# A change to a kernel

A Trainium2 kernel in Tile for eight cores. Each change is traced through the code before it is run; then its result is given, and at the end why.

## The inputs

From the reference program:

~~~python
kernel_name = 'mk_adj_resnorm_d4_adj_r2_09accc'
~~~

The reference program's inputs, by name, type and shape, before any split over the cores:

~~~text
x: bfloat16 [16, 512, 128]
adj: bfloat16 [512, 512]
L0_gnn_node_vec1: bfloat16 [512, 10]
L0_gnn_node_vec2: bfloat16 [10, 512]
L0_gnn_W: bfloat16 [896, 128]
L0_gnn_b: bfloat16 [128]
L1_gnn_W1: bfloat16 [256, 128]
L1_gnn_b1: bfloat16 [256]
L1_gnn_g1: bfloat16 [256]
L1_gnn_be1: bfloat16 [256]
L1_gnn_W2: bfloat16 [128, 256]
L1_gnn_b2: bfloat16 [128]
L1_gnn_g2: bfloat16 [128]
L1_gnn_be2: bfloat16 [128]
L2_gnn_Wg0: bfloat16 [128, 128]
L2_gnn_bg0: bfloat16 [128]
L2_gnn_Wg1: bfloat16 [128, 128]
L2_gnn_bg1: bfloat16 [128]
L2_gnn_Wih: bfloat16 [4, 512, 128]
L2_gnn_Whh: bfloat16 [4, 512, 128]
L2_gnn_bih: bfloat16 [4, 512]
L2_gnn_bhh: bfloat16 [4, 512]
L3_gnn_alpha_train: bfloat16 [512]
L3_gnn_w: bfloat16 [128, 128]
L3_gnn_d: bfloat16 [128]
L3_gnn_fc_in_w: bfloat16 [128, 128]
L3_gnn_fc_in_b: bfloat16 [128]
~~~

## The kernel

This version passes the check below. Parts that the changes do not touch are left out, as marked.

~~~python
import math
from contextlib import ExitStack
from concourse import mybir
BF = mybir.dt.bfloat16
F32 = mybir.dt.float32
I32 = mybir.dt.int32
ALU = mybir.AluOpType
ACTF = mybir.ActivationFunctionType
AX = mybir.AxisListType
def input_shard_spec():
    return {"x": (("core_a", "core_b", "hbm"), None, None)}
def kernel(tc, ins, outs):
    nc = tc.nc
    out = outs[0]
    GROUPS = [list(range(8))]
    DT = 1.0 / 8.0
    EPS = 1e-5
    S128 = math.sqrt(128.0)
    V, A, P, TE = nc.vector, nc.scalar, nc.gpsimd, nc.tensor
    mm = nc.tensor.matmul
    GATE = [2, 0, 1, 3]
    with ExitStack() as es:
        sb = es.enter_context(tc.sbuf_pool(name="sb", bufs=1))
        wk = es.enter_context(tc.sbuf_pool(name="wk", bufs=2))
        pp = es.enter_context(tc.psum_pool(name="pp", bufs=1))
        es.enter_context(tc.manual_schedule())
        cnt = [0]
        def T(shape, dt, name):
            return sb.tile(shape, dt, name=name)
        def PS(bank, shape=(128, 512), dt=F32):
            cnt[0] += 1
            return pp.tile(list(shape), dt, name="ps%d" % cnt[0], offset=2048 * bank)
# ... lines 33 to 38 left out
        W2n = T([128, 256], BF, "W2n")
        Wg0 = T([128, 128], BF, "Wg0")
        Wg1 = T([128, 128], BF, "Wg1")
        Wihn = T([128, 4, 4, 128], BF, "Wihn")
        Whhn = T([128, 3, 4, 128], BF, "Whhn")
        w3 = T([128, 128], BF, "w3")
        fc = T([128, 128], BF, "fc")
        alp = T([128, 4], BF, "alp")
        b8 = T([128, 4, 128], BF, "b8")
        cols = T([128, 12], BF, "cols")
        adjv = ins["adj"].rearrange("(p t) m -> p t m", t=4)
# ... lines 50 to 54 left out
        nc.scalar.dma_start(out=W0[:], in_=ins["L0_gnn_W"].rearrange("(k d) o -> d k o", d=128))
        A.preload_act_table_set("natural_log_exp_and_others")
        idn = T([128, 128], BF, "idn")
        ones = T([128, 128], BF, "ones")
        nones = T([128, 1], BF, "nones")
        E4 = T([128, 4, 512], BF, "E4")
        onesw = T([128, 512], BF, "onesw")
        V.memset(idn[:], 0.0)
        V.memset(onesw[:], 1.0)
        V.memset(ones[:], 1.0)
        V.memset(E4[:], 0.0)
        V.memset(nones[:], -1.0)
        V.memset(b8[:], 0.0)
        P.affine_select(out=idn[:], in_=idn[:], compare_op=ALU.not_equal, fill=1.0, base=0,
                        pattern=[[-1, 128]], channel_multiplier=1)
        Cm = T([128, 128], BF, "Cm")
        P.tensor_scalar(Cm[:], idn[:], -1.0 / 128.0, None, ALU.add)
        P.affine_select(out=E4[:], in_=E4[:], compare_op=ALU.not_equal, fill=1.0, base=0,
                        pattern=[[1, 4], [-1, 512]], channel_multiplier=4)
        def col(name, j, n=1):
            nc.sync.dma_start(out=cols[:, j:j + n], in_=ins[name][:].rearrange("(c p) -> p c", p=128))
# ... lines 76 to 95 left out
        b0c, g1c, be1c, g2c, be2c = cols[:, 0:1], cols[:, 1:3], cols[:, 3:5], cols[:, 5:6], cols[:, 6:7]
        bg0c, bg1c, d3c, fcbc = cols[:, 7:8], cols[:, 8:9], cols[:, 9:10], cols[:, 10:11]
        def bc(ap, n=128):
            return ap.to_broadcast([128, n])
        def rep4(ap, k=4):
            return ap.unsqueeze(1).to_broadcast([ap.shape[0], k, 128])
        def rb(ap):
            return ap.unsqueeze(2).to_broadcast([128, ap.shape[1], 128])
        WihT = T([128, 4, 4, 128], BF, "WihT")
        WhhT = T([128, 3, 4, 128], BF, "WhhT")
# ... lines 106 to 112 left out
        Q = T([128, 9, 128], F32, "Q")
# ... lines 114 to 116 left out
        S = T([128, 8, 128], F32, "S")
        Fb = T([128, 9, 128], F32, "Fb")
        G = T([128, 9, 128], BF, "G")
        bin9 = T([128, 9], F32, "bin9")
        bef = T([128, 9, 128], F32, "bef")
        bet = T([128, 9, 128], BF, "bet")
        ind = T([128, 4, 256], BF, "ind")
        icol = T([128, 4], BF, "icol")
        Dg0 = T([128, 128], BF, "Dg0")
        ale = T([128, 4], F32, "ale")
        alcb = T([128, 4], BF, "alcb")
        PT = T([128, 4, 512], BF, "PT")
        tmpP = T([128, 4, 512], BF, "tmpP")
        CB = [float(math.comb(8, a)) for a in range(9)]
        def f_tr(W, D, q, bank, eng):
            p = PS(bank, (128, 4, 128), BF)
            for s in range(4):
                TE.transpose(p[:, s, :], W[:, q, GATE[s], :], idn[:])
            return lambda e=eng: e(out=D[:, q], in_=p[:])
        def f_c0():
            P.tensor_copy(out=idf[:], in_=idn[:])
            P.tensor_scalar(idc[:], idf[:], 1.0 - DT, None, ALU.mult)
            P.tensor_scalar(Q[:, 0, :], idf[:], -1.0 / 128.0, None, ALU.add)
            P.tensor_scalar(S[:, 7, :], Q[:, 0, :], DT, None, ALU.mult)
            for a in range(9):
                P.memset(bin9[:, a:a + 1], CB[a])
        def f_m2():
            p = PS(2, (128, 128))
            mm(p[:], lhsT=wTf[:, 1, :], rhs=wTf[:, 0, :], start=True, stop=True)
            V.scalar_tensor_tensor(out=M1[:], in0=p[:], scalar=DT, in1=idc[:], op0=ALU.mult, op1=ALU.add)
        def f_a():
            p = PS(3, (128, 2, 128))
            mm(p[:, 0, :], lhsT=M1[:], rhs=Q[:, 0, :], start=True, stop=True, skip_group_check=True)
            mm(p[:, 1, :], lhsT=M1[:], rhs=M1[:], start=True, stop=True, skip_group_check=True)
            A.copy(out=Q[:, 1, :], in_=p[:, 0, :])
            A.copy(out=M2[:], in_=p[:, 1, :])
        def f_b():
            p = PS(0, (128, 3, 128))
            mm(p[:, 0:2, :], lhsT=M2[:], rhs=Q[:, 0:2, :], start=True, stop=True, skip_group_check=True)
            mm(p[:, 2, :], lhsT=M2[:], rhs=M2[:], start=True, stop=True, skip_group_check=True)
            A.copy(out=Q[:, 2:4, :], in_=p[:, 0:2, :])
            A.copy(out=M4[:], in_=p[:, 2, :])
        def f_c():
            p = PS(0, (128, 4, 128))
            mm(p[:], lhsT=M4[:], rhs=Q[:, 0:4, :], start=True, stop=True)
            return lambda: A.copy(out=Q[:, 4:8, :], in_=p[:])
        def f_d():
            p = PS(6, (128, 128))
            mm(p[:], lhsT=M4[:], rhs=Q[:, 4, :], start=True, stop=True)
            return lambda: V.tensor_copy(out=Q[:, 8, :], in_=p[:])
        def f_S(a, bank):
            p = PS(bank, (128, 128))
            mm(p[:], lhsT=ImM[:], rhs=S[:, a, :], start=True, stop=True)
            def ev():
                V.scalar_tensor_tensor(out=S[:, a - 1, :], in0=Q[:, 8 - a, :], scalar=DT * CB[a], in1=p[:],
                                       op0=ALU.mult, op1=ALU.add)
                if a == 1:
                    P.tensor_add(out=S[:, 0, :], in0=S[:, 0, :], in1=Q[:, 0, :])
            return ev
        def f_F(i, bank):
            p = PS(bank, (128, 3, 128))
            mm(p[:], lhsT=fcf[:], rhs=Q[:, 3 * i:3 * i + 3, :], start=True, stop=True)
            return lambda eng: eng(out=Fb[:, 3 * i:3 * i + 3, :], in_=p[:])
        def f_G(a):
            if a == 8:
                P.tensor_copy(out=G[:, 8, :], in_=Fb[:, 0, :])
            else:
                P.tensor_scalar(Fb[:, 8 - a, :], Fb[:, 8 - a, :], CB[a], None, ALU.mult)
                P.tensor_add(out=G[:, a, :], in0=Fb[:, 8 - a, :], in1=S[:, a, :])
        betc = T([128, 9], BF, "betc")
        Qb = T([128, 9, 128], BF, "Qb")
        def f_B0(bank):
            p = PS(bank, (128, 9))
            for k in range(9):
                mm(p[:, k:k + 1], lhsT=Qb[:, k, :], rhs=fcbc, start=True, stop=True, skip_group_check=True)
            return lambda: V.tensor_mul(out=betc[:], in0=p[:], in1=bin9[:])
        def f_B(i, bank, eng):
            p = PS(bank, (128, 3, 128))
            for j in range(3):
                mm(p[:, j, :], lhsT=bc(betc[:, 3 * i + j:3 * i + j + 1]), rhs=idn[:], start=True, stop=True,
                   skip_group_check=True)
            eng(out=bet[:, 3 * i:3 * i + 3, :], in_=p[:])
        def f_al():
            V.tensor_scalar(ale[:], ale[:], 1.0, None, ALU.add)
            V.reciprocal(ale[:], ale[:])
            V.tensor_scalar(alcb[:], ale[:], 0.5 * DT, None, ALU.mult)
        def f_ind():
            P.tensor_add(out=icol[:], in0=idn[:, 0:4], in1=idn[:, 4:8])
            for s in range(4):
                P.tensor_copy(out=ind[:, s, :], in_=bc(icol[:, GATE[s]:GATE[s] + 1], 256))
            P.tensor_mul(out=Dg0[:], in0=idn[:], in1=bc(bg0c))
        def f_PT(u):
            P.tensor_sub(out=tmpP[:, u, :], in0=AT[:, u, :], in1=E4[:, u, :])
            P.tensor_mul(out=PT[:, u, :], in0=tmpP[:, u, :], in1=al_bc[:])
        def warm(bank, n, w=512):
            p = PS(bank)
            for _ in range(n):
                mm(p[:, 0:w], lhsT=onesw[:, 0:128], rhs=onesw[:, 0:w], start=True, stop=True)
# ... lines 215 to 220 left out
        V.tensor_copy(out=nv1T[:], in_=p[0:10])
# ... lines 222 to 233 left out
        def expo(t):
            e = wk.tile([128, 512], BF, name="e")
            A.activation(e[:], zs[t][:], ACTF.Exp, bias=nmx[:, t:t + 1], accum_out=ssum[:, t:t + 1])
        AT = T([128, 4, 512], BF, "AT")
        pA = [PS(b, (128, 4, 128), BF) for b in (5, 6, 7, 0)]
        for t in range(4):
            for u in range(4):
                TE.transpose(pA[u][:, t, :], A_sb[:, t, u::4], idn[:])
        def evA(eng, u):
            eng(out=AT[:, u, :].rearrange("q (p t) -> q t p", t=4), in_=pA[u][:])
        expo(0)
# ... lines 245 to 256 left out
        A.copy(out=xT[:, 0, :].rearrange("q (p t) -> q t p", t=4), in_=p[:, 0])
        pxT = p
        def bcast(cl, name, bank, eng):
            p = PS(bank)
            for t in range(4):
# ... lines 262 to 268 left out
        P.tensor_add(out=wt[:, 0, :], in0=W0[:, 0, :], in1=idn[:])
        P.tensor_add(out=wt[:, 1:3, :], in0=W0[:, 1:3, :], in1=W0[:, 3:5, :])
        P.tensor_copy(out=wt[:, 3:5, :], in_=W0[:, 5:7, :])
# ... lines 272 to 276 left out
        V.tensor_reduce(out=wm[:], in_=wt[:], op=ALU.add, axis=AX.X)
        V.tensor_scalar(wm[:], wm[:], -1.0 / 128.0, None, ALU.mult)
        Wc = T([128, 5, 128], BF, "Wc")
        P.tensor_tensor(out=Wc[:], in0=wt[:], in1=rb(wm[:]), op=ALU.add)
        AE = T([128, 4, 512], BF, "AE")
# ... lines 282 to 286 left out
        V.tensor_mul(out=a4[:], in0=ssum[:], in1=rs[:])
        V.tensor_copy(out=xT[:, 1, :].rearrange("q (p t) -> q t p", t=4), in_=pxT[:, 1])
        s_bc = T([128, 512], BF, "s_bc")
# ... lines 290 to 292 left out
        A.copy(out=s_bc[:], in_=p[:])
# ... lines 294 to 309 left out
        A.copy(out=wTf[:, 0, :], in_=p_m1[:])
# ... lines 311 to 325 left out
        def l0mm(b, ks):
            for k in ks:
                for t in range(4):
                    src = xT[:, b, t::4] if k == 0 else scl[:, k - 1, b, t::4]
                    mm(pl0[b][:, t, :], lhsT=src, rhs=Wc[:, k, :], start=False, stop=(t == 3 and k == 4),
                       skip_group_check=True)
# ... lines 332 to 336 left out
        AH = T([128, 4, 512], BF, "AH")
        for u in (2, 3):
            P.tensor_mul(out=AH[:, u, :], in0=AE[:, u, :], in1=di_bc[:])
        V.tensor_mul(out=AH[:, 0:2, :], in0=AE[:, 0:2, :], in1=di_bc[:].unsqueeze(1).to_broadcast([128, 2, 512]))
        f_m2()
        P.tensor_sub(out=ImM[:], in0=idf[:], in1=M1[:])
        P.tensor_copy(out=fcf[:], in_=fc[:])
        P.tensor_copy(out=fcbf[:], in_=fcbc)
# ... lines 345 to 350 left out
        def sumsq(p, n, eng, name):
            if eng is A:
                ss = T([128, n], F32, "ss" + name)
                for t in range(n):
                    j2 = wk.tile([128, 128], BF, name="j2a")
                    A.activation(j2[:], p[:, t, :], ACTF.Square, accum_out=ss[:, t:t + 1])
                return ss[:], 1.0 / 128.0
            st = T([128, n, 6], F32, "st" + name)
            mv = T([128, n, 2], F32, "mv" + name)
            for t in range(n):
                V.bn_stats(out=st[:, t, :], in_=p[:, t, :])
            for t in range(n):
                V.bn_aggr(out=mv[:, t, :], in_=st[:, t, :])
            return mv[:, :, 1], 1.0
        def rstd_act(r, ss, scale, n, name):
            l = wk.tile([128, n], F32, name="ln" + name)
            A.activation(l[:], ss, ACTF.Ln, scale=scale, bias=EPS)
            A.activation(r, l[:], ACTF.Exp, scale=-0.5)
        r0 = [T([128, 4], F32, "rl0_%d" % b) for b in range(2)]
        rd0 = [T([128, 4], F32, "rdl0_%d" % b) for b in range(2)]
        ss = [sumsq(pl0[0], 4, A, "l0"), sumsq(pl0[1], 4, V, "l0")]
# ... lines 372 to 375 left out
        A.copy(out=W12T[:], in_=pW12[:])
# ... lines 377 to 385 left out
        st1 = T([128, 2, 2, 6], F32, "st1")
        def agg1(b, us):
            for u in us:
                mm(pag[b][:], lhsT=x1d[:, b, u, :], rhs=AH[:, u, :], start=(u == 0), stop=(u == 3))
        def w1mm(b):
            for c in range(2):
                p = PS(3 + 2 * b + c)
                mm(p[:], lhsT=W12T[:, c, :], rhs=agT[:, b, :], start=True, stop=True)
                V.bn_stats(out=st1[:, c, b, :], in_=p[:])
                h1p[b, c] = p
# ... lines 396 to 398 left out
        A.copy(out=agT[:, 0, :], in_=pag[0][:])
# ... lines 400 to 402 left out
        A.copy(out=agT[:, 1, :], in_=pag[1][:])
        evS = f_S(7, 1)
# ... lines 405 to 408 left out
        def send(snd, n, name):
            rcv = T([128, 8, n, 3], F32, name)
            with tc.collective(replica_groups=GROUPS, shared_outs=[rcv[:]], sems=1) as cc:
                inc = cc.remote_dma_broadcast_einops(rcv[:].rearrange("p r c k -> p r (c k)"),
                                                     snd[:].rearrange("p c k -> p (c k)"),
                                                     remote_sem=cc.sems[0], repeat="R p f -> S p R f")
                cc.wait_inc(cc.sems[0], inc, acquire=[rcv[:]])
            return rcv
        def bn_scale(rcv, n, gam, bet, name, mid):
            mv = T([128, n, 2], F32, name + "mv")
            for c in range(n):
                V.bn_aggr(out=mv[:, c, :], in_=rcv[:, :, c, :])
            mid()
            rstd = T([128, n], F32, name + "r")
            l = T([128, n], F32, name + "l")
            A.activation(l[:], mv[:, :, 1], ACTF.Ln, bias=EPS)
            A.activation(rstd[:], l[:], ACTF.Exp, scale=-0.5)
            sc = T([128, n], F32, name + "sc")
            nsc = T([128, n], F32, name + "nsc")
            sh = T([128, n], F32, name + "sh")
            V.scalar_tensor_tensor(out=nsc[:], in0=rstd[:], scalar=-1.0, in1=gam, op0=ALU.mult, op1=ALU.mult)
            V.tensor_mul(out=sc[:], in0=rstd[:], in1=gam)
            for c in range(n):
                V.scalar_tensor_tensor(out=sh[:, c:c + 1], in0=mv[:, c, 0:1], scalar=nsc[:, c:c + 1],
                                       in1=bet[:, c:c + 1], op0=ALU.mult, op1=ALU.add)
            return sc, sh
        rcv1 = send(snd1, 2, "rcv1")
        evS()
        f_al()
        evt0 = f_tr(Wihn, WihT, 0, 2, A.copy)
        evt1 = f_tr(Wihn, WihT, 1, 7, A.copy)
        evt0()
        f_b()
        evt1()
        evt = f_tr(Wihn, WihT, 2, 0, V.tensor_copy)
        evS = f_S(6, 7)
        al_bc, al_ev = bcast(alcb, "al_bc", 2, None)
        def mid1():
            evt()
            evS()
        sc1, sh1 = bn_scale(rcv1, 2, g1c, be1c, "e1", mid1)
        fc_ev = f_c()
        oT = T([128, 2, 512], BF, "oT")
# ... lines 452 to 455 left out
        for b in range(2):
            A.activation(hh[:, b, 0, :], h1p[b, 0][:], ACTF.Relu, bias=sh1[:, 0:1], scale=sc1[:, 0:1])
            V.tensor_scalar(hl[:, b, :], h1p[b, 1][:], sc1[:, 1:2], sh1[:, 1:2], ALU.mult, ALU.add)
            V.tensor_scalar(hh[:, b, 1, :], hl[:, b, :], 0.0, None, ALU.max)
            for c in range(2):
                mm(po[b][:], lhsT=W12T[:, 2 + c, :], rhs=hh[:, b, c, :], start=(c == 0), stop=(c == 1))
        al_ev(A.copy)
        fc_ev()
        evS = f_S(5, 0)
        for b in range(2):
            V.bn_stats(out=st2[:, b, :], in_=po[b][:])
            A.copy(out=oT[:, b, :], in_=po[b][:])
        V.bn_aggr(out=snd2[:, 0, 1:3], in_=st2[:])
        rcv2 = send(snd2, 1, "rcv2")
        evS()
        px2 = [PS(3, (128, 4, 128)), PS(4, (128, 4, 128))]
        for b in range(2):
            mm(px2[b][:], lhsT=idn[:], rhs=x1[:, b], start=True, stop=False, skip_group_check=True)
        f_tr(Whhn, WhhT, 0, 5, V.tensor_copy)()
        evS = f_S(4, 0)
        evd = f_d()
        ev0 = f_F(0, 1)
        ev1 = f_F(1, 7)
        warm(6, 2)
        sc2, sh2 = bn_scale(rcv2, 1, g2c, be2c, "e2", evS)
        ev0(A.copy)
        ev1(A.copy)
        SC = T([128, 128], BF, "SC")
        DC = T([128, 128], BF, "DC")
        V.tensor_scalar(SC[:], Cm[:], sc2[:, 0:1], None, ALU.mult)
        V.tensor_scalar(DC[:], Cm[:], sh2[:, 0:1], None, ALU.mult)
        evd()
        evS = f_S(3, 5)
        evS()
        P.tensor_copy(out=Qb[:], in_=Q[:])
        x2 = T([128, 2, 4, 128], BF, "x2")
        for b in range(2):
            for t in range(4):
                mm(px2[b][:, t, :], lhsT=oT[:, b, t::4], rhs=SC[:], start=False, stop=False, skip_group_check=True)
            mm(px2[b][:], lhsT=ones[:], rhs=rep4(DC[:]), start=False, stop=True, skip_group_check=True)
        rx = [T([128, 4], F32, "rx2_%d" % b) for b in range(2)]
        warm(0, 2)
        evS = f_S(2, 5)
        ev2 = f_F(2, 1)
        evB0 = f_B0(2)
        ssx = [sumsq(px2[0], 4, A, "x2"), sumsq(px2[1], 4, V, "x2")]
        for b in range(2):
            rstd_act(rx[b][:], *ssx[b], 4, "x2%d" % b)
            V.tensor_tensor(out=x2[:, b], in0=px2[b][:], in1=rb(rx[b][:]), op=ALU.mult)
        ev2(A.copy)
        evS()
        evB0()
        hT = T([128, 2, 512], BF, "hT")
        ag = T([128, 2, 512], BF, "ag")
        h1 = T([128, 2, 512], BF, "h1")
        gr = T([128, 2, 4, 128], BF, "gr")
        pa = [PS(7), PS(1)]
        for b in range(2):
            for u in range(4):
                mm(pa[b][:], lhsT=x2[:, b, u, :], rhs=AT[:, u, :], start=(u == 0), stop=(u == 3))
            (A.copy if b == 0 else V.tensor_copy)(out=ag[:, b, :], in_=pa[b][:])
        pb = [PS(5), PS(6)]
        for b in range(2):
            mm(pb[b][:], lhsT=Dg0[:], rhs=s_bc[:], start=True, stop=False)
            mm(pb[b][:], lhsT=Wg0[:], rhs=ag[:, b, :], start=False, stop=True)
            A.activation(h1[:, b, :], pb[b][:], ACTF.Relu)
        f_S(1, 0)()
        pc = [PS(3, (128, 4, 128)), PS(4, (128, 4, 128))]
        for b in range(2):
            mm(pc[b][:], lhsT=bc(bg1c), rhs=rep4(idn[:]), start=True, stop=False, skip_group_check=True)
            for t in range(4):
                mm(pc[b][:, t, :], lhsT=h1[:, b, t::4], rhs=Wg1[:], start=False, stop=(t == 3), skip_group_check=True)
            (A.copy if b == 0 else V.tensor_copy)(out=gr[:, b], in_=pc[b][:])
        A.preload_act_table_set("sigmoid_and_others")
        HB = T([128, 2, 512], BF, "HB")
        units = []
        for b in range(2):
            us = []
            for half in range(2):
                sl = slice(256 * half, 256 * half + 256)
                us.append(dict(q=0, k=0, n=256, x=hT[:, b, sl], dst=HB[:, b, sl], last=True))
            for q, n, e in ((1, 256, 512), (2, 170, 510), (3, 128, 512)):
                for k in range(q + 1):
                    us.append(dict(q=q, k=k, n=n, x=HB[:, b, k:e:q + 1], dst=HB[:, b, q:e:q + 1], last=(k == q)))
            units.append(us)
        NU = len(units[0])
        def pre(b, i):
            if i >= NU:
                return
            u = units[b][i]
            n, q, k = u["n"], u["q"], u["k"]
            if q == 0:
                g = PS(2 * ((2 * i + b) % 3), (128, 4, 256))
            elif q < 3:
                g = PS(2 * (2 * b + i % 2), (128, 4, 256))
            else:
                g = PS(2 * b + i % 2, (128, 4, 128))
            u["g"] = g
            s = 3 if k == 0 else 2
            for lo, hi in ((0, 4),) if q == 3 else ((0, 2), (s, 4)):
                mm(g[:, lo:hi, 0:n], lhsT=b8[:, q, :], rhs=ind[:, lo:hi, 0:n], start=True, stop=False,
                   skip_group_check=True)
            if k > 0:
                for j in range(4):
                    mm(g[:, j, 0:n], lhsT=WihT[:, q, j, :], rhs=u["x"], start=False, stop=False, skip_group_check=True)
        def rec(b, i):
            u = units[b][i]
            g, n, q, k = u["g"], u["n"], u["q"], u["k"]
            for j in ((0, 1, 2, 3) if k else (0, 1, 3)):
                if k:
                    mm(g[:, j, 0:n], lhsT=WhhT[:, q - 1, j, :], rhs=units[b][i - 1]["h"], start=False,
                       stop=True, skip_group_check=True)
                else:
                    mm(g[:, j, 0:n], lhsT=WihT[:, q, j, :], rhs=u["x"], start=False, stop=True, skip_group_check=True)
        def gates(b, i):
            u = units[b][i]
            g, n, k = u["g"], u["n"], u["k"]
            gt = wk.tile([128, 256], BF, name="gt%d" % b)
            sg = wk.tile([128, 3, 256], BF, name="sg%d" % b)
            u["sg"] = sg
            A.activation(gt[:, 0:n], g[:, 0, 0:n], ACTF.Tanh)
            e = 3 if k else 2
            A.activation(sg[:, 0:e - 1, 0:n], g[:, 1:e, 0:n], ACTF.Sigmoid)
            c = wk.tile([128, 256], BF, name="c%d" % b)
            u["c"] = c
            if k:
                fcv = wk.tile([128, 256], BF, name="fc%d" % b)
                V.tensor_mul(out=c[:, 0:n], in0=sg[:, 0, 0:n], in1=gt[:, 0:n])
                V.tensor_mul(out=fcv[:, 0:n], in0=sg[:, 1, 0:n], in1=units[b][i - 1]["c"][:, 0:n])
                V.tensor_add(out=c[:, 0:n], in0=c[:, 0:n], in1=fcv[:, 0:n])
            else:
                V.tensor_mul(out=c[:, 0:n], in0=sg[:, 0, 0:n], in1=gt[:, 0:n])
        def outp(b, i, part=None):
            u = units[b][i]
            g, n = u["g"], u["n"]
            sg = u["sg"]
            if part != 1:
                A.activation(sg[:, 2, 0:n], g[:, 3, 0:n], ACTF.Sigmoid)
            if part == 0:
                return
            tcn = wk.tile([128, 256], BF, name="tc%d" % b)
            A.activation(tcn[:, 0:n], u["c"][:, 0:n], ACTF.Tanh)
            if u["last"]:
                V.tensor_mul(out=u["dst"], in0=sg[:, 2, 0:n], in1=tcn[:, 0:n])
            else:
                h = wk.tile([128, 256], BF, name="h%d" % b)
                V.tensor_mul(out=h[:, 0:n], in0=sg[:, 2, 0:n], in1=tcn[:, 0:n])
                u["h"] = h[:, 0:n]
        x3 = T([128, 2, 4, 128], BF, "x3")
        x3T = T([128, 2, 4, 128], BF, "x3T")
        mh = T([128, 8], F32, "mh")
        P.memset(mh[:], -0.5)
        st3 = T([128, 2, 4, 6], F32, "st3")
        mv3 = T([128, 2, 4, 2], F32, "mv3")
        ve3 = T([128, 2, 4], F32, "ve3")
        r3 = T([128, 2, 4], F32, "r3")
        p3 = {}
        def l_mm(b, ts, bank):
            p3[b, ts] = PS(bank, (128, len(ts), 128))
            for i, t in enumerate(ts):
                p = p3[b, ts][:, i, :]
                mm(p, lhsT=idn[:], rhs=x2[:, b, t, :], start=(i == 0), stop=False, skip_group_check=True)
                mm(p, lhsT=HB[:, b, t::4], rhs=Cm[:], start=False, stop=(i == len(ts) - 1), skip_group_check=True)
        def l_st(b, ts, t):
            V.bn_stats(out=st3[:, b, t, :], in_=p3[b, ts][:, t - ts[0], :])
        def l_ag(b, t):
            V.bn_aggr(out=mv3[:, b, t, :], in_=st3[:, b, t, :])
        def l_no(b, ts, t):
            V.tensor_scalar(x3[:, b, t, :], p3[b, ts][:, t - ts[0], :], r3[:, b, t:t + 1], None, ALU.mult)
        def l_tr(b, ts, bank, eng):
            p = PS(bank, (128, len(ts), 128), BF)
            for i, t in enumerate(ts):
                TE.transpose(p[:, i, :], x3[:, b, t, :], idn[:])
            eng(out=x3T[:, b, ts[0]:ts[-1] + 1, :], in_=p[:])
        T012, T3 = (0, 1, 2), (3,)
        VC = V.tensor_copy
        def fl(i, pos):
            if pos == 0:
                if i == 7:
                    l_mm(0, T012, 6)
                    l_mm(1, T012, 7)
                elif i == 8:
                    l_st(1, T012, 0)
                elif i == 10:
                    l_no(0, T012, 2)
                    l_no(1, T012, 0)
            else:
                if i == 7:
                    for t in T012:
                        l_st(0, T012, t)
                    f_B(0, 5, VC)
                elif i == 8:
                    l_st(1, T012, 1)
                    l_st(1, T012, 2)
                    for b in range(2):
                        for t in T012:
                            l_ag(b, t)
                    P.tensor_scalar(ve3[:, :, 0:3], mv3[:, :, 0:3, 1], EPS, None, ALU.add)
                    P.tensor_tensor(out=r3[:, :, 0:3], in0=ve3[:, :, 0:3],
                                    in1=mh[:, 0:6].rearrange("p (b t) -> p b t", b=2), op=ALU.pow)
                    f_B(1, 5, VC)
                elif i == 9:
                    l_no(0, T012, 0)
                    l_no(0, T012, 1)
                    f_B(2, 5, VC)
        for u in range(4):
            f_PT(u)
        for a in range(8, -1, -1):
            f_G(a)
        pre(0, 0)
        pre(0, 1)
        pre(1, 0)
        pe = [PS(6), PS(7)]
        for b in range(2):
            for u in range(4):
                mm(pe[b][:], lhsT=gr[:, b, u, :], rhs=AT[:, u, :], start=(u == 0), stop=(u == 3))
            if b == 0:
                A.activation(hT[:, b, :], pe[b][:], ACTF.Relu)
            else:
                V.tensor_scalar(hT[:, b, :], pe[b][:], 0.0, None, ALU.max)
        order = [(0, 0), (0, 1), (1, 0), (1, 1)]
        for b, i in order[:3]:
            rec(b, i)
        e1 = f_tr(Wihn, WihT, 3, 6, VC)
        e2 = f_tr(Whhn, WhhT, 1, 7, VC)
        for j, (b, i) in enumerate(order):
            gates(b, i)
            outp(b, i, part=0)
            if j == 0:
                e1()
                pre(1, 1)
                rec(1, 1)
                e3 = f_tr(Whhn, WhhT, 2, 6, VC)
                warm(7, 5)
            if j == 1:
                e2()
            if j > 0:
                outp(*order[j - 1], part=1)
            if j == 2:
                e3()
                pre(0, 2)
            if j == 3:
                rec(0, 2)
        outp(1, 1, part=1)
        pre(1, 2)
        for i in range(2, NU):
            if i > 2:
                rec(0, i)
            gates(0, i)
            rec(1, i)
            gates(1, i)
            pre(0, i + 1)
            pre(1, i + 1)
            fl(i, 0)
            outp(0, i)
            outp(1, i)
            fl(i, 1)
        A.preload_act_table_set("natural_log_exp_and_others")
        l_tr(0, T012, 6, VC)
        l_mm(0, T3, 4)
        l_mm(1, T3, 5)
        warm(3, 3)
        l_st(0, T3, 3)
        l_st(1, T3, 3)
        l_ag(0, 3)
        l_ag(1, 3)
        l_no(1, T012, 1)
        l_no(1, T012, 2)
        A.activation(ve3[:, :, 3], mv3[:, :, 3, 1], ACTF.Ln, bias=EPS)
        A.activation(r3[:, :, 3], ve3[:, :, 3], ACTF.Exp, scale=-0.5)
        l_no(0, T3, 3)
        l_no(1, T3, 3)
        l_tr(1, T012, 7, A.copy)
        l_tr(0, T3, 6, A.copy)
        l_tr(1, T3, 7, A.copy)
        fin = T([128, 2, 4, 128], BF, "fin")
        every = T([128, 8, 2, 4, 128], BF, "every")
        outv = out.rearrange("(r b) (p t) d -> b p r t d", b=2, t=4)
        for b in range(2):
            Zp = None
            for a in range(8, -1, -1):
                base = 4 * b + 2 * (a % 2)
                ps = [PS(base + h, (128, 2, 128)) for h in range(2)]
                def tl(t):
                    return ps[t // 2][:, t % 2, :]
                for t in range(4):
                    mm(tl(t), lhsT=x3T[:, b, t, :], rhs=G[:, a, :], start=(t % 2 == 0), stop=(a == 8),
                       skip_group_check=True)
                if a < 8:
                    order = [(u, t) for u in (0, 1) for t in range(3)]
                    order += [(u, t) for u in (2, 3) for t in range(2)]
                    order += [(u, 2) for u in (2, 3)] + [(u, 3) for u in range(4)]
                    for u, t in order:
                        mm(tl(t), lhsT=PT[:, u, t::4], rhs=Zp[:, u, :], start=False, stop=(u == 3),
                           skip_group_check=True)
                Z = wk.tile([128, 4, 128], BF if a > 0 else F32, name="Z%d" % (a > 0))
                for h in range(2):
                    V.tensor_tensor(out=Z[:, 2 * h:2 * h + 2, :], in0=ps[h][:], in1=rep4(bet[:, 8 - a, :], 2), op=ALU.add)
                Zp = Z
            sf = T([128, 4], F32, "sf%d" % b)
            rf = T([128, 4], F32, "rf%d" % b)
            for t in range(4):
                j2 = wk.tile([128, 128], BF, name="j3%d" % (t % 2))
                if t < 2:
                    A.activation(j2[:], Zp[:, t, :], ACTF.Square, accum_out=sf[:, t:t + 1])
                else:
                    V.scalar_tensor_tensor(out=j2[:], in0=Zp[:, t, :], scalar=1.0, in1=Zp[:, t, :], op0=ALU.mult,
                                           op1=ALU.mult, accum_out=sf[:, t:t + 1])
            rstd_act(rf[:], sf[:], 1.0 / 128.0, 4, "f")
            for t in range(4):
                if t < 2:
                    V.tensor_scalar(fin[:, b, t, :], Zp[:, t, :], rf[:, t:t + 1], None, ALU.mult)
                else:
                    A.mul(fin[:, b, t, :], Zp[:, t, :], rf[:, t:t + 1])
            with tc.collective(replica_groups=GROUPS, shared_outs=[every[:, :, b]], sems=1) as cc:
                inc = cc.remote_dma_broadcast_einops(every[:, :, b].rearrange("p r t d -> p r (t d)"),
                                                     fin[:, b].rearrange("p t d -> p (t d)"),
                                                     remote_sem=cc.sems[0], repeat="R p f -> S p R f")
                cc.wait_inc(cc.sems[0], inc, acquire=[every[:, :, b]])
            for hf in range(2):
                rr = slice(4 * hf, 4 * hf + 4)
                (nc.sync if hf == 0 or b == 0 else nc.scalar).dma_start(out=outv[b][:, rr], in_=every[:, rr, b])
~~~

## The check

Each version is built for the chip and then run in the instruction-level simulator with its race detector on. The run must end, and the outputs must be finite and agree with the reference within bounds. A version can fail by a data race, a semaphore race, a deadlock, NaN or inf, wrong values, a read of memory that it has not written, or a refusal by the build. The simulator fills memory that was never written with NaN and refuses most reads of bytes that still belong to an earlier tile. Tile gives a tile its slot at its first write; tiles of one tag take their slots in the order in which the code first writes them, while other ready work may be reordered; a deadlock over slots is found when the kernel is built.

## Change 1, to the kernel above

~~~diff
--- before.py
+++ after.py
@@ -18,7 +18,7 @@
     S128 = math.sqrt(128.0)
     V, A, P, TE = nc.vector, nc.scalar, nc.gpsimd, nc.tensor
     mm = nc.tensor.matmul
-    GATE = [2, 0, 1, 3]
+    GATE = [0, 1, 2, 3]
     with ExitStack() as es:
         sb = es.enter_context(tc.sbuf_pool(name="sb", bufs=1))
         wk = es.enter_context(tc.sbuf_pool(name="wk", bufs=2))
@@ -476,8 +476,11 @@
         evd = f_d()
         ev0 = f_F(0, 1)
         ev1 = f_F(1, 7)
-        warm(6, 2)
-        sc2, sh2 = bn_scale(rcv2, 1, g2c, be2c, "e2", evS)
+        evt = f_tr(Wihn, WihT, 3, 2, V.tensor_copy)
+        def mid2():
+            evS()
+            evt()
+        sc2, sh2 = bn_scale(rcv2, 1, g2c, be2c, "e2", mid2)
         ev0(A.copy)
         ev1(A.copy)
         SC = T([128, 128], BF, "SC")
@@ -494,8 +497,9 @@
                 mm(px2[b][:, t, :], lhsT=oT[:, b, t::4], rhs=SC[:], start=False, stop=False, skip_group_check=True)
             mm(px2[b][:], lhsT=ones[:], rhs=rep4(DC[:]), start=False, stop=True, skip_group_check=True)
         rx = [T([128, 4], F32, "rx2_%d" % b) for b in range(2)]
-        warm(0, 2)
         evS = f_S(2, 5)
+        evt1 = f_tr(Whhn, WhhT, 1, 0, V.tensor_copy)
+        evt2 = f_tr(Whhn, WhhT, 2, 7, V.tensor_copy)
         ev2 = f_F(2, 1)
         evB0 = f_B0(2)
         ssx = [sumsq(px2[0], 4, A, "x2"), sumsq(px2[1], 4, V, "x2")]
@@ -503,31 +507,46 @@
             rstd_act(rx[b][:], *ssx[b], 4, "x2%d" % b)
             V.tensor_tensor(out=x2[:, b], in0=px2[b][:], in1=rb(rx[b][:]), op=ALU.mult)
         ev2(A.copy)
+        A.preload_act_table_set("sigmoid_and_others")
         evS()
         evB0()
+        evt1()
+        evt2()
+        VC = V.tensor_copy
         hT = T([128, 2, 512], BF, "hT")
+        HB = T([128, 2, 512], BF, "HB")
         ag = T([128, 2, 512], BF, "ag")
         h1 = T([128, 2, 512], BF, "h1")
         gr = T([128, 2, 4, 128], BF, "gr")
-        pa = [PS(7), PS(1)]
-        for b in range(2):
+        gp = {}
+        def evac(b, dst, src, relu):
+            if b == 0:
+                A.activation(dst, src, ACTF.Relu) if relu else A.copy(out=dst, in_=src)
+            else:
+                V.tensor_scalar(dst, src, 0.0, None, ALU.max) if relu else VC(out=dst, in_=src)
+        def g1(b, us, bank):
+            if us[0] == 0:
+                gp[b] = PS(bank)
+            for u in us:
+                mm(gp[b][:], lhsT=x2[:, b, u, :], rhs=AT[:, u, :], start=(u == 0), stop=(u == 3))
+            if us[-1] == 3:
+                evac(b, ag[:, b, :], gp[b][:], False)
+        def g2(b, bank):
+            p = PS(bank)
+            mm(p[:], lhsT=Dg0[:], rhs=s_bc[:], start=True, stop=False)
+            mm(p[:], lhsT=Wg0[:], rhs=ag[:, b, :], start=False, stop=True)
+            evac(b, h1[:, b, :], p[:], True)
+        def g3(b, bank):
+            p = PS(bank, (128, 4, 128))
+            mm(p[:], lhsT=bc(bg1c), rhs=rep4(idn[:]), start=True, stop=False, skip_group_check=True)
+            for t in range(4):
+                mm(p[:, t, :], lhsT=h1[:, b, t::4], rhs=Wg1[:], start=False, stop=(t == 3), skip_group_check=True)
+            evac(b, gr[:, b], p[:], False)
+        def g4(b, bank):
+            p = PS(bank)
             for u in range(4):
-                mm(pa[b][:], lhsT=x2[:, b, u, :], rhs=AT[:, u, :], start=(u == 0), stop=(u == 3))
-            (A.copy if b == 0 else V.tensor_copy)(out=ag[:, b, :], in_=pa[b][:])
-        pb = [PS(5), PS(6)]
-        for b in range(2):
-            mm(pb[b][:], lhsT=Dg0[:], rhs=s_bc[:], start=True, stop=False)
-            mm(pb[b][:], lhsT=Wg0[:], rhs=ag[:, b, :], start=False, stop=True)
-            A.activation(h1[:, b, :], pb[b][:], ACTF.Relu)
-        f_S(1, 0)()
-        pc = [PS(3, (128, 4, 128)), PS(4, (128, 4, 128))]
-        for b in range(2):
-            mm(pc[b][:], lhsT=bc(bg1c), rhs=rep4(idn[:]), start=True, stop=False, skip_group_check=True)
-            for t in range(4):
-                mm(pc[b][:, t, :], lhsT=h1[:, b, t::4], rhs=Wg1[:], start=False, stop=(t == 3), skip_group_check=True)
-            (A.copy if b == 0 else V.tensor_copy)(out=gr[:, b], in_=pc[b][:])
-        A.preload_act_table_set("sigmoid_and_others")
-        HB = T([128, 2, 512], BF, "HB")
+                mm(p[:], lhsT=gr[:, b, u, :], rhs=AT[:, u, :], start=(u == 0), stop=(u == 3))
+            evac(b, hT[:, b, :], p[:], True)
         units = []
         for b in range(2):
             us = []
@@ -539,71 +558,72 @@
                     us.append(dict(q=q, k=k, n=n, x=HB[:, b, k:e:q + 1], dst=HB[:, b, q:e:q + 1], last=(k == q)))
             units.append(us)
         NU = len(units[0])
+        def slots(k):
+            return ((0, 0), (1, 1), (2, 2), (3, 3)) if k else ((0, 0), (1, 3), (2, 2))
         def pre(b, i):
             if i >= NU:
                 return
             u = units[b][i]
             n, q, k = u["n"], u["q"], u["k"]
-            if q == 0:
-                g = PS(2 * ((2 * i + b) % 3), (128, 4, 256))
-            elif q < 3:
-                g = PS(2 * (2 * b + i % 2), (128, 4, 256))
+            if q < 3:
+                g = PS(4 * b + 2 * (i % 2), (128, 4, 256))
             else:
-                g = PS(2 * b + i % 2, (128, 4, 128))
+                g = PS(4 * b + i % 2, (128, 4, 128))
             u["g"] = g
-            s = 3 if k == 0 else 2
-            for lo, hi in ((0, 4),) if q == 3 else ((0, 2), (s, 4)):
-                mm(g[:, lo:hi, 0:n], lhsT=b8[:, q, :], rhs=ind[:, lo:hi, 0:n], start=True, stop=False,
+            if k:
+                parts = ((slice(0, 4), slice(0, 4)),) if q == 3 else ((slice(0, 2), slice(0, 2)), (slice(2, 4), slice(2, 4)))
+            elif q == 3:
+                parts = ((slice(0, 2), slice(0, 4, 3)), (slice(2, 3), slice(2, 3)))
+            else:
+                parts = ((slice(0, 2), slice(0, 4, 3)), (slice(2, 3), slice(2, 3)))
+            for m, (d, s) in enumerate(parts):
+                mm(g[:, d, 0:n], lhsT=b8[:, q, :], rhs=ind[:, s, 0:n], start=(m == 0 or q < 3), stop=False,
                    skip_group_check=True)
             if k > 0:
-                for j in range(4):
-                    mm(g[:, j, 0:n], lhsT=WihT[:, q, j, :], rhs=u["x"], start=False, stop=False, skip_group_check=True)
+                for j, w in slots(k):
+                    mm(g[:, j, 0:n], lhsT=WihT[:, q, w, :], rhs=u["x"], start=False, stop=False, skip_group_check=True)
         def rec(b, i):
             u = units[b][i]
             g, n, q, k = u["g"], u["n"], u["q"], u["k"]
-            for j in ((0, 1, 2, 3) if k else (0, 1, 3)):
+            for j, w in slots(k):
                 if k:
-                    mm(g[:, j, 0:n], lhsT=WhhT[:, q - 1, j, :], rhs=units[b][i - 1]["h"], start=False,
+                    mm(g[:, j, 0:n], lhsT=WhhT[:, q - 1, w, :], rhs=units[b][i - 1]["h"], start=False,
                        stop=True, skip_group_check=True)
                 else:
-                    mm(g[:, j, 0:n], lhsT=WihT[:, q, j, :], rhs=u["x"], start=False, stop=True, skip_group_check=True)
+                    mm(g[:, j, 0:n], lhsT=WihT[:, q, w, :], rhs=u["x"], start=False, stop=True, skip_group_check=True)
         def gates(b, i):
             u = units[b][i]
             g, n, k = u["g"], u["n"], u["k"]
             gt = wk.tile([128, 256], BF, name="gt%d" % b)
             sg = wk.tile([128, 3, 256], BF, name="sg%d" % b)
-            u["sg"] = sg
-            A.activation(gt[:, 0:n], g[:, 0, 0:n], ACTF.Tanh)
-            e = 3 if k else 2
-            A.activation(sg[:, 0:e - 1, 0:n], g[:, 1:e, 0:n], ACTF.Sigmoid)
+            u["o"] = sg[:, 2 if k else 1, 0:n]
+            A.activation(sg[:, 0:2, 0:n], g[:, 0:2, 0:n], ACTF.Sigmoid)
+            A.activation(gt[:, 0:n], g[:, 2, 0:n], ACTF.Tanh)
             c = wk.tile([128, 256], BF, name="c%d" % b)
             u["c"] = c
             if k:
                 fcv = wk.tile([128, 256], BF, name="fc%d" % b)
+                V.tensor_mul(out=fcv[:, 0:n], in0=sg[:, 1, 0:n], in1=units[b][i - 1]["c"][:, 0:n])
                 V.tensor_mul(out=c[:, 0:n], in0=sg[:, 0, 0:n], in1=gt[:, 0:n])
-                V.tensor_mul(out=fcv[:, 0:n], in0=sg[:, 1, 0:n], in1=units[b][i - 1]["c"][:, 0:n])
                 V.tensor_add(out=c[:, 0:n], in0=c[:, 0:n], in1=fcv[:, 0:n])
             else:
                 V.tensor_mul(out=c[:, 0:n], in0=sg[:, 0, 0:n], in1=gt[:, 0:n])
-        def outp(b, i, part=None):
+        def outp(b, i):
             u = units[b][i]
             g, n = u["g"], u["n"]
-            sg = u["sg"]
-            if part != 1:
-                A.activation(sg[:, 2, 0:n], g[:, 3, 0:n], ACTF.Sigmoid)
-            if part == 0:
-                return
+            if u["k"]:
+                A.activation(u["o"], g[:, 3, 0:n], ACTF.Sigmoid)
             tcn = wk.tile([128, 256], BF, name="tc%d" % b)
             A.activation(tcn[:, 0:n], u["c"][:, 0:n], ACTF.Tanh)
             if u["last"]:
-                V.tensor_mul(out=u["dst"], in0=sg[:, 2, 0:n], in1=tcn[:, 0:n])
+                V.tensor_mul(out=u["dst"], in0=u["o"], in1=tcn[:, 0:n])
             else:
                 h = wk.tile([128, 256], BF, name="h%d" % b)
-                V.tensor_mul(out=h[:, 0:n], in0=sg[:, 2, 0:n], in1=tcn[:, 0:n])
+                V.tensor_mul(out=h[:, 0:n], in0=u["o"], in1=tcn[:, 0:n])
                 u["h"] = h[:, 0:n]
         x3 = T([128, 2, 4, 128], BF, "x3")
         x3T = T([128, 2, 4, 128], BF, "x3T")
-        mh = T([128, 8], F32, "mh")
+        mh = T([128, 4], F32, "mh")
         P.memset(mh[:], -0.5)
         st3 = T([128, 2, 4, 6], F32, "st3")
         mv3 = T([128, 2, 4, 2], F32, "mv3")
@@ -611,162 +631,67 @@
         r3 = T([128, 2, 4], F32, "r3")
         p3 = {}
         def l_mm(b, ts, bank):
-            p3[b, ts] = PS(bank, (128, len(ts), 128))
+            p = PS(bank, (128, len(ts), 128))
             for i, t in enumerate(ts):
-                p = p3[b, ts][:, i, :]
-                mm(p, lhsT=idn[:], rhs=x2[:, b, t, :], start=(i == 0), stop=False, skip_group_check=True)
-                mm(p, lhsT=HB[:, b, t::4], rhs=Cm[:], start=False, stop=(i == len(ts) - 1), skip_group_check=True)
-        def l_st(b, ts, t):
-            V.bn_stats(out=st3[:, b, t, :], in_=p3[b, ts][:, t - ts[0], :])
-        def l_ag(b, t):
-            V.bn_aggr(out=mv3[:, b, t, :], in_=st3[:, b, t, :])
-        def l_no(b, ts, t):
-            V.tensor_scalar(x3[:, b, t, :], p3[b, ts][:, t - ts[0], :], r3[:, b, t:t + 1], None, ALU.mult)
+                p3[b, t] = p[:, i, :]
+                mm(p[:, i, :], lhsT=idn[:], rhs=x2[:, b, t, :], start=(i == 0), stop=False, skip_group_check=True)
+                mm(p[:, i, :], lhsT=HB[:, b, t::4], rhs=Cm[:], start=False, stop=(i == len(ts) - 1),
+                   skip_group_check=True)
+        def l_st(b, ts):
+            for t in ts:
+                V.bn_stats(out=st3[:, b, t, :], in_=p3[b, t])
+        def l_ag(b, ts):
+            for t in ts:
+                V.bn_aggr(out=mv3[:, b, t, :], in_=st3[:, b, t, :])
+            sl = slice(ts[0], ts[-1] + 1)
+            P.tensor_scalar(ve3[:, b, sl], mv3[:, b, sl, 1], EPS, None, ALU.add)
+            P.tensor_tensor(out=r3[:, b, sl], in0=ve3[:, b, sl], in1=mh[:, 0:len(ts)], op=ALU.pow)
+        def l_no(b, ts):
+            for t in ts:
+                V.tensor_scalar(x3[:, b, t, :], p3[b, t], r3[:, b, t:t + 1], None, ALU.mult)
         def l_tr(b, ts, bank, eng):
             p = PS(bank, (128, len(ts), 128), BF)
             for i, t in enumerate(ts):
                 TE.transpose(p[:, i, :], x3[:, b, t, :], idn[:])
-            eng(out=x3T[:, b, ts[0]:ts[-1] + 1, :], in_=p[:])
-        T012, T3 = (0, 1, 2), (3,)
-        VC = V.tensor_copy
-        def fl(i, pos):
-            if pos == 0:
-                if i == 7:
-                    l_mm(0, T012, 6)
-                    l_mm(1, T012, 7)
-                elif i == 8:
-                    l_st(1, T012, 0)
-                elif i == 10:
-                    l_no(0, T012, 2)
-                    l_no(1, T012, 0)
-            else:
-                if i == 7:
-                    for t in T012:
-                        l_st(0, T012, t)
-                    f_B(0, 5, VC)
-                elif i == 8:
-                    l_st(1, T012, 1)
-                    l_st(1, T012, 2)
-                    for b in range(2):
-                        for t in T012:
-                            l_ag(b, t)
-                    P.tensor_scalar(ve3[:, :, 0:3], mv3[:, :, 0:3, 1], EPS, None, ALU.add)
-                    P.tensor_tensor(out=r3[:, :, 0:3], in0=ve3[:, :, 0:3],
-                                    in1=mh[:, 0:6].rearrange("p (b t) -> p b t", b=2), op=ALU.pow)
-                    f_B(1, 5, VC)
-                elif i == 9:
-                    l_no(0, T012, 0)
-                    l_no(0, T012, 1)
-                    f_B(2, 5, VC)
-        for u in range(4):
-            f_PT(u)
-        for a in range(8, -1, -1):
-            f_G(a)
-        pre(0, 0)
-        pre(0, 1)
-        pre(1, 0)
-        pe = [PS(6), PS(7)]
-        for b in range(2):
-            for u in range(4):
-                mm(pe[b][:], lhsT=gr[:, b, u, :], rhs=AT[:, u, :], start=(u == 0), stop=(u == 3))
-            if b == 0:
-                A.activation(hT[:, b, :], pe[b][:], ACTF.Relu)
-            else:
-                V.tensor_scalar(hT[:, b, :], pe[b][:], 0.0, None, ALU.max)
-        order = [(0, 0), (0, 1), (1, 0), (1, 1)]
-        for b, i in order[:3]:
-            rec(b, i)
-        e1 = f_tr(Wihn, WihT, 3, 6, VC)
-        e2 = f_tr(Whhn, WhhT, 1, 7, VC)
-        for j, (b, i) in enumerate(order):
-            gates(b, i)
-            outp(b, i, part=0)
-            if j == 0:
-                e1()
-                pre(1, 1)
-                rec(1, 1)
-                e3 = f_tr(Whhn, WhhT, 2, 6, VC)
-                warm(7, 5)
-            if j == 1:
-                e2()
-            if j > 0:
-                outp(*order[j - 1], part=1)
-            if j == 2:
-                e3()
-                pre(0, 2)
-            if j == 3:
-                rec(0, 2)
-        outp(1, 1, part=1)
-        pre(1, 2)
-        for i in range(2, NU):
-            if i > 2:
-                rec(0, i)
-            gates(0, i)
-            rec(1, i)
-            gates(1, i)
-            pre(0, i + 1)
-            pre(1, i + 1)
-            fl(i, 0)
-            outp(0, i)
-            outp(1, i)
-            fl(i, 1)
-        A.preload_act_table_set("natural_log_exp_and_others")
-        l_tr(0, T012, 6, VC)
-        l_mm(0, T3, 4)
-        l_mm(1, T3, 5)
-        warm(3, 3)
-        l_st(0, T3, 3)
-        l_st(1, T3, 3)
-        l_ag(0, 3)
-        l_ag(1, 3)
-        l_no(1, T012, 1)
-        l_no(1, T012, 2)
-        A.activation(ve3[:, :, 3], mv3[:, :, 3, 1], ACTF.Ln, bias=EPS)
-        A.activation(r3[:, :, 3], ve3[:, :, 3], ACTF.Exp, scale=-0.5)
-        l_no(0, T3, 3)
-        l_no(1, T3, 3)
-        l_tr(1, T012, 7, A.copy)
-        l_tr(0, T3, 6, A.copy)
-        l_tr(1, T3, 7, A.copy)
+            return lambda: eng(out=x3T[:, b, ts[0]:ts[-1] + 1, :], in_=p[:])
         fin = T([128, 2, 4, 128], BF, "fin")
         every = T([128, 8, 2, 4, 128], BF, "every")
         outv = out.rearrange("(r b) (p t) d -> b p r t d", b=2, t=4)
-        for b in range(2):
-            Zp = None
-            for a in range(8, -1, -1):
-                base = 4 * b + 2 * (a % 2)
-                ps = [PS(base + h, (128, 2, 128)) for h in range(2)]
-                def tl(t):
-                    return ps[t // 2][:, t % 2, :]
-                for t in range(4):
-                    mm(tl(t), lhsT=x3T[:, b, t, :], rhs=G[:, a, :], start=(t % 2 == 0), stop=(a == 8),
+        Zs = {}
+        def h_mm(b, a):
+            base = 4 * b + 2 * (a % 2)
+            ps = [PS(base + h, (128, 2, 128)) for h in range(2)]
+            def tl(t):
+                return ps[t // 2][:, t % 2, :]
+            if a == 0:
+                for h in range(2):
+                    mm(ps[h][:], lhsT=bc(betc[:, 8:9]), rhs=rep4(idn[:], 2), start=True, stop=False,
                        skip_group_check=True)
-                if a < 8:
-                    order = [(u, t) for u in (0, 1) for t in range(3)]
-                    order += [(u, t) for u in (2, 3) for t in range(2)]
-                    order += [(u, 2) for u in (2, 3)] + [(u, 3) for u in range(4)]
-                    for u, t in order:
-                        mm(tl(t), lhsT=PT[:, u, t::4], rhs=Zp[:, u, :], start=False, stop=(u == 3),
-                           skip_group_check=True)
-                Z = wk.tile([128, 4, 128], BF if a > 0 else F32, name="Z%d" % (a > 0))
-                for h in range(2):
-                    V.tensor_tensor(out=Z[:, 2 * h:2 * h + 2, :], in0=ps[h][:], in1=rep4(bet[:, 8 - a, :], 2), op=ALU.add)
-                Zp = Z
-            sf = T([128, 4], F32, "sf%d" % b)
-            rf = T([128, 4], F32, "rf%d" % b)
             for t in range(4):
-                j2 = wk.tile([128, 128], BF, name="j3%d" % (t % 2))
-                if t < 2:
-                    A.activation(j2[:], Zp[:, t, :], ACTF.Square, accum_out=sf[:, t:t + 1])
-                else:
-                    V.scalar_tensor_tensor(out=j2[:], in0=Zp[:, t, :], scalar=1.0, in1=Zp[:, t, :], op0=ALU.mult,
-                                           op1=ALU.mult, accum_out=sf[:, t:t + 1])
-            rstd_act(rf[:], sf[:], 1.0 / 128.0, 4, "f")
-            for t in range(4):
-                if t < 2:
-                    V.tensor_scalar(fin[:, b, t, :], Zp[:, t, :], rf[:, t:t + 1], None, ALU.mult)
-                else:
-                    A.mul(fin[:, b, t, :], Zp[:, t, :], rf[:, t:t + 1])
+                mm(tl(t), lhsT=x3T[:, b, t, :], rhs=G[:, a, :], start=(t % 2 == 0 and a > 0), stop=(a == 8),
+                   skip_group_check=True)
+            if a < 8:
+                order = [(u, t) for u in (0, 1) for t in range(3)]
+                order += [(u, t) for u in (2, 3) for t in range(2)]
+                order += [(u, 2) for u in (2, 3)] + [(u, 3) for u in range(4)]
+                for u, t in order:
+                    mm(tl(t), lhsT=PT[:, u, t::4], rhs=Zs[b][:, u, :], start=False, stop=(u == 3),
+                       skip_group_check=True)
+            return ps
+        def h_ev(b, a, ps):
+            Z = wk.tile([128, 4, 128], BF, name="Z%d" % b)
+            for h in range(2):
+                V.tensor_tensor(out=Z[:, 2 * h:2 * h + 2, :], in0=ps[h][:], in1=rep4(bet[:, 8 - a, :], 2), op=ALU.add)
+            Zs[b] = Z
+        def h_step(b, a):
+            h_ev(b, a, h_mm(b, a))
+        def final(b):
+            ps = h_mm(b, 0)
+            ss = [sumsq(ps[0], 2, A, "f0%d" % b), sumsq(ps[1], 2, V, "f1%d" % b)]
+            for h in range(2):
+                rf = T([128, 2], F32, "rf%d%d" % (b, h))
+                rstd_act(rf[:], *ss[h], 2, "f%d" % h)
+                V.tensor_tensor(out=fin[:, b, 2 * h:2 * h + 2, :], in0=ps[h][:], in1=rb(rf[:]), op=ALU.mult)
             with tc.collective(replica_groups=GROUPS, shared_outs=[every[:, :, b]], sems=1) as cc:
                 inc = cc.remote_dma_broadcast_einops(every[:, :, b].rearrange("p r t d -> p r (t d)"),
                                                      fin[:, b].rearrange("p t d -> p (t d)"),
@@ -775,3 +700,107 @@
             for hf in range(2):
                 rr = slice(4 * hf, 4 * hf + 4)
                 (nc.sync if hf == 0 or b == 0 else nc.scalar).dma_start(out=outv[b][:, rr], in_=every[:, rr, b])
+        for u in range(4):
+            f_PT(u)
+        for a in range(8, -1, -1):
+            f_G(a)
+        T012, T3 = (0, 1, 2), (3,)
+        R4 = (0, 1, 2, 3)
+        g1(0, R4, 6)
+        f_B(0, 5, VC)
+        f_B(1, 1, VC)
+        f_B(2, 2, VC)
+        g2(0, 3)
+        f_S(1, 0)()
+        g1(1, (0, 1), 5)
+        g3(0, 4)
+        pre(0, 0)
+        g1(1, (2, 3), 5)
+        pre(0, 1)
+        g4(0, 7)
+        g2(1, 4)
+        rec(0, 0)
+        rec(0, 1)
+        gates(0, 0)
+        gates(0, 1)
+        g3(1, 6)
+        outp(0, 0)
+        pre(0, 2)
+        outp(0, 1)
+        g4(1, 7)
+        pre(1, 0)
+        rec(0, 2)
+        pre(0, 3)
+        gates(0, 2)
+        rec(1, 0)
+        pre(1, 1)
+        rec(1, 1)
+        gates(1, 0)
+        outp(0, 2)
+        gates(1, 1)
+        outp(1, 0)
+        rec(0, 3)
+        pre(0, 4)
+        gates(0, 3)
+        outp(1, 1)
+        pre(1, 2)
+        outp(0, 3)
+        for i in range(4, NU):
+            j = i - 2
+            rec(0, i)
+            gates(0, i)
+            rec(1, j)
+            gates(1, j)
+            pre(0, i + 1)
+            pre(1, j + 1)
+            if i == 8:
+                l_mm(0, T012, 2)
+            if i == 10:
+                l_no(0, (2,))
+                ev = l_tr(0, T012, 3, VC)
+            outp(0, i)
+            outp(1, j)
+            if i == 8:
+                l_st(0, T012)
+            if i == 9:
+                l_ag(0, T012)
+                l_no(0, (0, 1))
+        l_mm(0, T3, 2)
+        ev()
+        l_st(0, T3)
+        l_ag(0, T3)
+        rec(1, 9)
+        gates(1, 9)
+        pre(1, 10)
+        l_no(0, T3)
+        l_mm(1, T012, 6)
+        ev = l_tr(0, T3, 3, A.copy)
+        outp(1, 9)
+        ev()
+        rec(1, 10)
+        gates(1, 10)
+        z = h_mm(0, 8)
+        h_ev(0, 8, z)
+        l_st(1, T012)
+        l_ag(1, T012)
+        outp(1, 10)
+        z = h_mm(0, 7)
+        l_mm(1, T3, 7)
+        l_st(1, T3)
+        h_ev(0, 7, z)
+        l_ag(1, T3)
+        z = h_mm(0, 6)
+        A.preload_act_table_set("natural_log_exp_and_others")
+        l_no(1, T012)
+        h_ev(0, 6, z)
+        z = h_mm(0, 5)
+        l_no(1, T3)
+        h_ev(0, 5, z)
+        ev = l_tr(1, R4, 6, A.copy)
+        ev()
+        for a in range(4, 0, -1):
+            h_step(0, a)
+        final(0)
+        for a in range(8, 0, -1):
+            h_step(1, a)
+        final(1)
~~~

### Trace

1. Hunks, in order.
 - `GATE` becomes `[0, 1, 2, 3]`; it touches `f_tr` (WihT, WhhT) and `f_ind` (`ind`).
 - `warm(6, 2)` goes; `f_tr(Wihn, WihT, 3, 2, ...)` on bank 2 comes, drained in `mid2`.
 - `warm(0, 2)` goes; `f_tr` of Whhn 1 and 2 on banks 0 and 7, drained after `evB0()`; the sigmoid table preload moves up.
 - The two-batch GNN block becomes functions `g1`..`g4`; `f_S(1, 0)()` leaves its place.
 - `slots`, `pre`, `rec`, `gates`, `outp` are reordered; banks become `4 * b + 2 * (i % 2)`, or `4 * b + i % 2` for q=3.
 - `mh` shrinks to `[128, 4]`; `l_*` become per batch; `h_mm`, `h_ev`, `final` replace the tail loop.
 - The last hunk holds the new issue order: `f_PT`, `f_G`, then GNN, LSTM, tail.

2. Gate order. `f_tr` puts native gate s in slot s, and `ind[:, s, :]` picks native bias rows s and s+4. For k=0, `slots` gives (0,0), (1,3), (2,2): i, o, g. The bias source `slice(0, 4, 3)` is gates 0 and 3, and `slice(2, 3)` is gate 2. `gates` takes Sigmoid over slots 0:2, Tanh over slot 2, and `u["o"]` is `sg[:, 1]`. For k>0 the slots are i, f, g, o, and `sg[:, 1]` multiplies the old `c`. Each weight, bias and function names the same gate.

3. Start flags. For q<3 a slot is 256 fp32, 1 KiB, so slots 0:2 and 2:4 are separate banks and each part starts its own. For q=3, k=0, all slots share one bank: part 0 starts, part 1 has `start=(m == 0 or q < 3)` = False and finds clear bits, so it overwrites, as the Trainium skill's PSUM page states for a matmul without the flag. In `h_mm` with a=0, one 256-column broadcast starts the bank and all later matmuls add.

4. Hunks two and three, banks. Open tiles at `mid2`: px2 on 3 and 4, `f_S(4, 0)` on 0, `f_d` on 6, `f_F` on 1 and 7, the new transpose on 2. `mid()` runs inside `bn_scale` before `evS` is rebound, so it drains banks 0 and 2. Next, `f_S(2, 5)`, transposes on 0 and 7, `f_F(2, 1)` and `f_B0(2)` are open together on distinct banks, and all are drained before `g1`. Nothing overlaps.

5. LSTM banks. Units per batch: 2+2+3+4 = 11. First trip: `pre(0, 0)` on 0,1 and `pre(0, 1)` on 2,3; `pre(0, 2)` returns to 0,1 after `gates(0, 0)`, the last PSUM read of a k=0 unit. Middle, i=6: `pre(0, 7)` wants bank 1, half of unit 6, whose slot 3 is read by `outp(0, 6)` later in the code. Is that a cycle? The release depends on every accessor, so PE waits for that Sigmoid; the Sigmoid needs only `rec(0, 6)`, earlier on PE, and the ACT work before it needs `rec(1, 4)`, earlier too. It is a stall, not a cycle. At i=8, `pre(1, 7)` on bank 5 waits in the same way for `outp(1, 6)`, which needs nothing from the `l_mm` behind it.

6. Last trips. i=10 has j=8; `pre(0, 11)` returns at `i >= NU`; units 9 and 10 of batch 1 follow by hand. `l_mm(0, T012, 2)` at i=8 reads HB columns 0..2 mod 4, final after `outp(0, 6)`, since q=3 writes only column 3 mod 4. `l_tr(0, T012, 3, VC)` takes bank 3, free since `outp(0, 5)`. The tail banks for batch 0 (0,1 and 2,3) and batch 1 (4,5 and 6,7) each follow a drained tile.

7. The final norm. One half of the rows now uses `V.bn_stats` variance instead of mean square. Is the mean zero? `Q[:, 0, :]` is idf minus 1/128, every Q, S and Fb keeps that factor on the right, so G and bet rows sum to zero. Variance equals mean square up to rounding. ps is one PSUM input, rf is in SBUF; legal on VectorE.

8. Activation tables. After the earlier sigmoid preload only copies, Relu, Sigmoid and Tanh run until `natural_log_exp_and_others` is preloaded; Ln and Exp in `final` follow that. The ScalarE page lists tanh in the sigmoid set and relu and copy as filler in every set, so this closes.

9. The moved `f_S(1, 0)()`. Who writes S before it is read? `f_c0` writes `S[:, 7, :]`. `f_S(a, ...)` writes `out=S[:, a - 1, :]`; a = 7, 6, 5, 4, 3, 2 fill S[6] down to S[1], the last at the `evS()` after the preload. S[0] has one printed writer: `f_S(1, ...)`, through VectorE's `scalar_tensor_tensor` and then, for `a == 1`, `P.tensor_add(out=S[:, 0, :], ...)`.

10. Reader: `f_G(a)` for a<8 issues `P.tensor_add(out=G[:, a, :], in0=Fb[:, 8 - a, :], in1=S[:, a, :])`. The new code runs
 `for a in range(8, -1, -1): f_G(a)`
 directly after `f_PT`, ahead of `g1(0, R4, 6)`. Trips: a=8 copies Fb[0]; a=7 reads S[7], written; a=4 reads S[4], written by `f_S(5, 0)`; a=1 reads S[1], written by `f_S(2, 5)`; a=0 reads S[0]. Only after that, past `f_B` and `g2(0, 3)`, comes `f_S(1, 0)()`.

11. Can ordering rescue it? Dependencies follow the traced access order, so the later write of S[0] is a write after the read and is made to wait for `f_G(0)`; the add also stands earlier on the GpSimd queue than the S[0] add of `f_S`. The removed line stood before the old `f_G` loop, so the old order wrote S[0] first. Lines left out could in principle fill S[0], but no printed line does, and the ones that use S are all shown.

12. Remaining places. `x3T`, `Zs`, `gp` and `p3` are filled before first use; `Zs[1]` is first read at a=7 after a=8. `mh[:, 0:len(ts)]` needs at most 3 of 4 columns. `Z0` has two slots, and the a=6 tile reuses the a=8 slot after `h_mm(0, 7)`. `bcast`, partly left out, is unchanged.

13. Weighing. The gates, banks, start flags and tail hold up. The one fault, certain on every schedule, is `f_G(0)` reading `S[:, 0, :]` before any write. The bytes are never-written SBUF, filled with NaN, which would enter `G[:, 0, :]` and then both batches' last step. The read precedes any NaN output, so the forecast is a read of memory never written.

Verdict before the run: it reads memory that it has not written, or goes out of bounds (chance of passing: 4 in 100).

### Result

The version read memory that it had not written, or went out of bounds.

~~~text
concourse.bass_interp.WorkerFailure: Worker process crashed during simulation: 1 (exit code 1), 2 (exit code 1), 3 (exit code 1), 4 (exit code 1), 5 (exit code 1), 6 (exit code 1), 7 (exit code 1), 8 (exit code 1)
Worker 1 raised RuntimeError: Attempt to read data for sbuf tensor S_180 (id: 41) accessed memory that's uninitialized
(The other workers' errors are in this exception's `raised`, and on stderr.)
~~~

## Trying a fix

Steps 9 to 11 found this: tensor S_180 (id: 41) in worker 1's message is S, whose S[:, 0, :] f_G(0) reads too early. The repair must put f_G(0) after f_S(1, 0)(); moving only that trip keeps the new TensorE order.

~~~diff
--- before.py
+++ after.py
@@ -703,5 +703,5 @@
         for u in range(4):
             f_PT(u)
-        for a in range(8, -1, -1):
+        for a in range(8, 0, -1):
             f_G(a)
         T012, T3 = (0, 1, 2), (3,)
@@ -713,4 +713,5 @@
         g2(0, 3)
         f_S(1, 0)()
+        f_G(0)
         g1(1, (0, 1), 5)
         g3(0, 4)
~~~

The loop now reads S[7] down to S[1], all filled before it, and f_G(0) follows both writes of S[:, 0, :]. G[:, 0, :] is first needed in final(0), far later. No tile, bank or space is added. The remaining risk is a fault that the early stop hid, such as the new variance in final. The bank orders recounted from the printed lines close without a cycle, so a pass is likely. Chance of passing: 87 in 100.

The patched version passed the check.

The run confirms that the order S[0], then `f_G(0)`, removes the uninitialized read, and that no second fault stops this version in the simulator; it was not run on a chip. The patch cures the fault and gives up no part of the change: one trip moves, and `g1` to `g4` keep their new order. No run tested either hunk alone. The printed lines show no second read of this kind to mend.

## Why change 1 failed

The rule is the check's, as the message puts it for S: a read such as this add's, of SBUF that was never written, is refused. Before the change, `f_S(1, 0)()` stood ahead of the whole `f_G` loop, and that place alone protected its last trip. A chip would be harmed as well, by the code: G[0] would be formed from leftover bytes and enters each batch's last step through `rhs=G[:, a, :]` (not run).

The trace in hindsight. Steps 9 to 11 decided it, with the cause rightly named. The patched version's pass bears out steps 4, 5 and 6: the bank reuse, including `pre(0, 7)` waiting for `outp(0, 6)`, builds and runs in the simulator. It also supports steps 2, 3 and 7 on gate order, the unset start flag and variance in place of mean square, as far as the check's bounds reach. Step 11 left open that unseen lines might fill S[0]; the message, with the pass after one trip was moved, closes that. Step 12 relied on `bcast`, partly left out, being unchanged. The trace named no second fault, and the run showed none.

To carry over. When a block that fills one slice of a buffer is moved later, or a loop that reads the buffer is moved earlier, list the buffer's slices with their writers and run each reading loop to its last index, checking that each slice is written before its trip.
